# A change to a kernel

A Trainium2 kernel in raw Bass. Each change is traced through the code before it is run; then its result is given, and at the end why.

## The inputs

The reference program's inputs, by name, type and shape:

~~~text
x: float32 [8, 128, 128]
ctx_768: float32 [8, 128, 96]
mask_BxS_bf1: bool [8, 128]
mask_BxS2_bf1: bool [8, 128]
mask_BxS2_bk0: bool [8, 128]
L0_attn_Wq: float32 [128, 1024]
L0_attn_Wk: float32 [128, 1024]
L0_attn_Wv: float32 [128, 1024]
L0_attn_Wo: float32 [1024, 128]
L0_xattn_Wq: float32 [128, 512]
L0_xattn_Wk: float32 [96, 512]
L0_xattn_Wv: float32 [96, 512]
L0_xattn_Wout: float32 [512, 128]
L0_xattn_bout: float32 [128]
L0_ffn_router_w: float32 [8, 128]
L0_ffn_w1: float32 [8, 128, 512]
L0_ffn_b1: float32 [8, 512]
L0_ffn_w2: float32 [8, 512, 128]
L0_ffn_b2: float32 [8, 128]
L1_attn_Wq: float32 [16, 128, 64]
L1_attn_Wk: float32 [16, 128, 64]
L1_attn_Wv: float32 [16, 128, 64]
L1_attn_proj_w: float32 [128, 1024]
L1_attn_proj_b: float32 [128]
L1_xattn_Wq: float32 [128, 128]
L1_xattn_Wk: float32 [96, 128]
L1_xattn_Wv: float32 [96, 128]
L1_xattn_W_film_in: float32 [128, 256]
L1_xattn_b_film_in: float32 [256]
L1_xattn_W_film_out: float32 [128, 256]
L1_xattn_b_film_out: float32 [256]
L1_xattn_g_norm_in: float32 [128]
L1_xattn_b_norm_in: float32 [128]
L1_xattn_g_norm_out: float32 [128]
L1_xattn_b_norm_out: float32 [128]
L1_xattn_g_ffn: float32 [128]
L1_xattn_b_ffn: float32 [128]
L1_xattn_W1: float32 [128, 512]
L1_xattn_b1: float32 [512]
L1_xattn_W2: float32 [512, 128]
L1_xattn_b2: float32 [128]
L1_xattn_log_dt: float32 [128]
L1_xattn_A_re: float32 [128, 64]
L1_xattn_A_im: float32 [128, 64]
L1_xattn_C_re: float32 [128, 64]
L1_xattn_C_im: float32 [128, 64]
L1_xattn_D_skip: float32 [128]
L1_xattn_mod_gate: float32 []
L1_ffn_wqkv: float32 [2, 128, 1536]
L1_ffn_q_scale: float32 [2, 64]
L1_ffn_k_scale: float32 [2, 64]
L1_ffn_wo: float32 [2, 512, 128]
L1_ffn_ln_g: float32 [2, 128]
L1_ffn_ln_b: float32 [2, 128]
L1_ffn_w1: float32 [2, 128, 682]
L1_ffn_b1: float32 [2, 682]
L1_ffn_w2: float32 [2, 341, 128]
L1_ffn_b2: float32 [2, 128]
L2_attn_Wq: float32 [128, 128]
L2_attn_bq: float32 [128]
L2_attn_Wk: float32 [128, 128]
L2_attn_bk: float32 [128]
L2_attn_Wv: float32 [128, 128]
L2_attn_bv: float32 [128]
L2_attn_Wo: float32 [128, 128]
L2_attn_bo: float32 [128]
L2_attn_rel_k_emb: float32 [257, 8]
L2_attn_rel_v_emb: float32 [257, 8]
L2_xattn_Wq: float32 [128, 128]
L2_xattn_Wk: float32 [96, 128]
L2_xattn_Wv: float32 [96, 128]
L2_xattn_Wo: float32 [128, 128]
L2_ffn_gate_w: float32 [128, 8]
L2_ffn_w1: float32 [8, 128, 512]
L2_ffn_w2: float32 [8, 512, 128]
L3_attn_Wq_down: float32 [128, 1024]
L3_attn_Wk_down: float32 [128, 1024]
L3_attn_Wv_down: float32 [128, 1024]
L3_attn_Wq_up_c: float32 [64, 4]
L3_attn_Wq_up_e: float32 [64, 4]
L3_attn_Wk_up_c: float32 [64, 4]
L3_attn_Wk_up_e: float32 [64, 4]
L3_attn_Wv_up: float32 [64, 8]
L3_attn_Wc: float32 [128, 128]
L3_xattn_ln_x_g: float32 [96]
L3_xattn_ln_x_b: float32 [96]
L3_xattn_ln_l_g: float32 [128]
L3_xattn_ln_l_b: float32 [128]
L3_xattn_qn_g: float32 [64]
L3_xattn_kn_g: float32 [64]
L3_xattn_Wq: float32 [128, 128]
L3_xattn_Wkv: float32 [256, 96]
L3_xattn_Wlkv: float32 [256, 128]
L3_xattn_Wo: float32 [128, 128]
L3_xattn_bo: float32 [128]
L3_ffn_w_g: float32 [128, 8]
L3_ffn_c_fc: float32 [8, 128, 512]
L3_ffn_c_proj: float32 [8, 512, 128]
~~~

## The kernel

This version passes the check below. Parts that the changes do not touch are left out, as marked.

~~~python
import itertools
from contextlib import ExitStack
import numpy as np
import concourse.bass as bass
from concourse import mybir
LAYERS = (0, 1, 2, 3, 4, 5, 6, 7, 8, 9, 10, 11)
ALU = mybir.AluOpType
ACT = mybir.ActivationFunctionType
F32 = mybir.dt.float32
BF16 = mybir.dt.bfloat16
AX_X = mybir.AxisListType.X
ds = bass.ds
P = 128
B = 8
# ... lines 15 to 17 left out
BANK = 512
# ... lines 19 to 21 left out
    def __init__(self, sem, names, base=0):
        self.sem, self.names, self.now, self.base = sem, list(names), 0, base
# ... lines 24 to 42 left out
    def at(self, name, it=0):
        place = self.names.index(name)
        if isinstance(it, int) and it == self.last_turn:
            place -= sum(n in self.left_out for n in self.names[:place])
        return (it + 1) * len(self.names) + (self.base + place + 1)
# ... lines 48 to 59 left out
    def count(self, name):
        if name not in self.counts:
            self.counts[name] = Count(self.sem(name))
        self.counts[name].base = self.counts[name].raised
        return self.counts[name]
    def loop_marks(self, name, names, loops):
        count = self.count(name)
# ... lines 67 to 77 left out
        for _ in range(n):
# ... lines 79 to 81 left out
        for _ in range(n):
# ... lines 83 to 93 left out
        self.tensor, self.at = tensor, 0
# ... lines 95 to 106 left out
def layer_l0_xattn(core, tag, w):
    nc, ps, norm = core.nc, core.ps, NormInBlock(core, ready=2)
    next_norm = NormInBlock(core, earlier=norm)
    H, K = 8, 64
    CH = H * K // P
# ... lines 112 to 123 left out
    (ones_set, x_out, biased, filled, emptied, scores, tops, shifted, turned, exped, valued, inverse, normed, added) = (
        core.count(n) for n in (
            "ones_set", "x_out", "x_biased", "bank_filled", "bank_emptied", "attn_scores", "attn_tops", "attn_shifted",
            "attn_turned", "attn_exped", "attn_valued", "attn_inverse", "attn_normed", "attn_added"))
    TURNS = range(-1, B + 2)
    first = [("k", 0, 0), ("q", 0, 0), ("q", 0, 1)] + [("k", 0, i) for i in range(1, CH)]
# ... lines 130 to 306 left out
        self.sem, self.raised, self.base = sem, 0, 0
    def up(self, by=1):
        self.raised += by
        return by
    def at(self, n, by=1):
        return self.base + (n + 1) * by
class NormInBlock:
    EVENTS = ("stats", "aggr", "eps", "rstd", "xn", "turned")
    def __init__(self, core, src=None, out=None, earlier=None, ready=0):
        self.core, self.nc, self.ready = core, core.nc, ready
# ... lines 317 to 331 left out
        nc, core, half = self.nc, self.core, B // 2
# ... lines 333 to 342 left out
        core, half = self.core, B // 2
# ... lines 344 to 356 left out
        core, half = self.core, B // 2
# ... lines 358 to 369 left out
class SmallHeads:
# ... lines 371 to 373 left out
    def __init__(self, core, c, wo, more=None, o=None):
        self.core, self.nc, self.wo = core, core.nc, wo
# ... lines 376 to 436 left out
    def pe_back(self, pe, b, bank):
# ... lines 438 to 440 left out
        t.then_inc(self.back.sem, self.back.up())
# ... lines 442 to 482 left out
    def dve_norm(self, dve, b, bank):
        dve.wait_ge(self.back.sem, self.back.at(b))
# ... lines 485 to 530 left out
def layer_l2_xattn(core, tag, w):
    nc, ps, norm = core.nc, core.ps, NormInBlock(core, ready=1)
# ... lines 533 to 538 left out
        core.count(n) for n in ("ones_set", "keys_made", "values_made", "keys_out", "keys_read",
                                                "keys_out1", "values_out", "x_out", "queries_made", "queries_out"))
    keys_dve = core.count("moved")
    half = lambda h: slice(h * BANK, h * BANK + BANK)
    made = lambda bank: ps[bank][:, :].rearrange("p (b h d) -> p b h d", b=4, h=16)
    with nc.Block(tag, no_gpsimd_drain=True) as block:
# ... lines 545 to 594 left out
        def _(act):
# ... lines 596 to 607 left out
            for h in range(2):
                act.wait_ge(values_made.sem, values_made.at(h))
                nc.scalar.copy(sm.values_in(h), made(2 + h)).then_inc(values_out.sem, values_out.up())
# ... lines 611 to 632 left out
def layer_l3_attn(core, tag, w):
    nc, ps, norm = core.nc, core.ps, NormInBlock(core, ready=1)
    ahead = NormTwice(core, core.xn, earlier=norm)
    c = Carve(core.scratch)
    down = [w.take(8, P) for _ in range(3)]
# ... lines 638 to 643 left out
    (ones_set, eff_made, eff_out, x_out, made, rotated, k_summed, q_summed, keys_out, values_made, values_out) = (
        core.count(n) for n in ("ones_set", "eff_made", "eff_out", "x_out", "made", "rotated",
                                                "k_summed", "q_summed", "keys_out", "values_made", "values_out"))
# ... lines 647 to 651 left out
    with nc.Block(tag, no_gpsimd_drain=True) as block:
# ... lines 653 to 671 left out
        def _(pe):
            def effective(n):
                width = (32, 32, 16)[n]
# ... lines 675 to 678 left out
            def project(h, n):
                nc.tensor.matmul(ps[MADE_BANKS[h][n]][:, :], ORDER[n], core.xnT[:, half(h)], start=True, stop=True) \
                    .then_inc(made.sem, made.up())
# ... lines 682 to 761 left out
        def _(dve):
            norm.dve(dve)
            def rotate(h, n):
                name, table = (("k", cos), ("ks", sin), ("q", cos), ("qs", sin))[n]
                dve.wait_ge(made.sem, made.at(4 * h + n))
# ... lines 767 to 792 left out
class Route:
    BANK_OF_SCORES = 7
    def __init__(self, core, tag, c, w):
        self.core, self.nc, self.tag = core, core.nc, tag
# ... lines 797 to 799 left out
        self.picks, self.before = [c.take(B, 8) for _ in range(2)], [c.take(B, 8) for _ in range(2)]
# ... lines 801 to 803 left out
        at = 64 * n
# ... lines 805 to 807 left out
    def pe(self, pe):
        for b in range(B):
            mm = self.nc.tensor.matmul(self.scores()[:, b * 8:(b + 1) * 8], self.core.xnT[:, b * P:(b + 1) * P], self.wr,
                                       start=True, stop=True)
        mm.then_inc(self.scored.sem, self.scored.up())
# ... lines 813 to 837 left out
class RouteToPlaces(Route):
    CAP = int(2 * 1.25 * B * P // 8)
    CAP += CAP % 2
    FIRST, LAST = 2, 7
    TILES = -(-(LAST - FIRST) * CAP // P)
# ... lines 843 to 857 left out
        self.spots, self.row, self.given = c.take(2 * B, n), c.take(2 * B), c.take(2 * B)
        self.cleared, self.placed, self.sourced = (core.count(f"route_{n}") for n in ("cleared", "chosen", "gates"))
# ... lines 860 to 864 left out
    def pe_counts(self, pe, k):
# ... lines 866 to 868 left out
        mm = nc.tensor.matmul(counts, ones, self.before[k].rearrange("p b e -> p (b e)"), start=False, stop=(k == 0))
        if k == 1:
            mm = nc.tensor.matmul(self.by_batch(counts), ones, self.before[0][:, B - 1:B, :].broadcast_to([P, B, 8]),
                                  start=False, stop=True)
        mm.then_inc(self.counted.sem, self.counted.up())
# ... lines 874 to 919 left out
    def dve_given(self, dve):
# ... lines 921 to 924 left out
        nc.vector.tensor_reduce(self.given, self.spots, AX_X, ALU.add).then_inc(self.sourced.sem, self.sourced.up())
def expert_beside(buffer, width, e):
    at = width + 2 * BANK * e
    return buffer[:, at:at + BANK], buffer[:, at + BANK:at + 2 * BANK]
def mixture(core, tag, c, buffer, w1, w2, act_func, route, aside=None):
    nc, ps, x, norm = core.nc, core.ps, core.x, NormInBlock(core, ready=2)
    other = None if aside is None else NormInBlock(core, aside, aside, earlier=norm)
    ahead = NormInBlock(core, earlier=norm if other is None else other)
    E, HC = 8, 4
    UNITS, COUNTS_AT, ASIDE_AT = 2 * E, 2, 4
    UP_BANKS, Y_BANKS = (0, 1, 2, 3), (4, 5, 6)
    beside = [expert_beside(buffer, core.width[tag], e) for e in range(2)]
    wa, wb = [a for a, _ in beside], [b.rearrange("p (c d) -> p c d", c=HC) for _, b in beside]
    hT = [c.take(HC, BANK) for _ in range(2)]
    half = lambda h: slice(h * BANK, h * BANK + BANK)
    x_out, up_made, up_out, down_made, added = (core.count(n) for n in (
        "x_out", "expert_up", "expert_act", "expert_down", "expert_added"))
    loads = [core.count(f"expert_weights{s}") for s in range(2)]
    with nc.Block(tag, no_gpsimd_drain=True) as block:
        @block.sync
        def _(sp):
            for e in range(2, E):
                sp.wait_ge(down_made.sem, down_made.at(2 * (e - 2) + 1))
                load = loads[e % 2]
                sp.dma_start(wa[e % 2], w1[e]).then_inc(load.sem, load.up(16))
                sp.dma_start(wb[e % 2].rearrange("p c d -> p (c d)"), w2[e]).then_inc(load.sem, load.up(16))
# ... lines 951 to 960 left out
        def _(pe):
            def up(u):
                e, h = u // 2, u % 2
                if h == 0 and e < 2:
                    pe.wait_ge(core.expert_ahead[e], 32 * (EXPERTS_AHEAD.index(tag) + 1))
                elif h == 0:
                    pe.wait_ge(loads[e % 2].sem, loads[e % 2].at(e // 2 - 1, 32))
                for i in range(HC):
                    if u > 0:
                        pe.wait_ge(up_out.sem, up_out.at((u - 1) * HC + i))
                    nc.tensor.matmul(ps[UP_BANKS[i]][:, :], wa[e % 2][:, i * P:(i + 1) * P], core.xnT[:, half(h)],
                                     start=True, stop=True).then_inc(up_made.sem, up_made.up())
            def down(u):
                e, h = u // 2, u % 2
                pe.wait_ge(up_out.sem, up_out.at(u * HC + HC - 1))
                if u >= 3:
                    pe.wait_ge(added.sem, added.at(u - 3))
                for t in range(4):
                    for i in range(HC):
                        mm = nc.tensor.matmul(ps[Y_BANKS[u % 3]][:, t * P:(t + 1) * P], hT[h][:, i, t * P:(t + 1) * P],
                                              wb[e % 2][:, i, :], start=(i == 0), stop=(i == HC - 1))
                mm.then_inc(down_made.sem, down_made.up())
# ... lines 983 to 989 left out
            for u in range(1, UNITS + 1):
                if u < UNITS:
                    up(u)
                if u == COUNTS_AT:
                    route.pe_counts(pe)
                if u > 0:
                    down(u - 1)
            core.keep_clock(UP_BANKS[0], 1)
        @block.scalar
        def _(act):
            act.wait_ge(norm.turned.sem, norm.half(norm.turned, 0))
            nc.scalar.copy(core.xnT[:, half(0)], ps[Y_BANKS[0]][:, :]).then_inc(x_out.sem, x_out.up())
            core.load_table(act_func)
            for u in range(UNITS):
                if u == 1:
                    core.load_table(ACT.Exp)
                    route.act(act)
                    core.load_table(act_func)
                if u >= 2:
                    act.wait_ge(down_made.sem, down_made.at(u - 2))
                for i in range(HC):
                    act.wait_ge(up_made.sem, up_made.at(u * HC + i))
                    nc.scalar.activation(hT[u % 2][:, i, :], ps[UP_BANKS[i]][:, :], act_func) \
                        .then_inc(up_out.sem, up_out.up())
        @block.vector
        def _(dve):
# ... lines 1016 to 1018 left out
            nc.vector.tensor_copy(core.xnT[:, half(1)], ps[Y_BANKS[1]][:, :]).then_inc(x_out.sem, x_out.up())
            route.dve(dve)
            dve.wait_ge(route.done.sem, route.done.at(0))
            for u in range(UNITS):
                if u == ASIDE_AT and other is not None:
                    other.dve(dve)
                dve.wait_ge(down_made.sem, down_made.at(u))
                if u >= 2:
                    dve.wait_ge(added.sem, added.at(u - 2))
                for t in range(4):
                    b = u % 2 * 4 + t
                    v = nc.vector.scalar_tensor_tensor(
                        out=x[:, b, :], in0=ps[Y_BANKS[u % 3]][:, t * P:(t + 1) * P],
                        scalar=route.gates[:, u // 2, b:b + 1], in1=x[:, b, :], op0=ALU.mult, op1=ALU.add)
# ... lines 1033 to 1036 left out
def pe_logits(core, pe, tag, wr, done):
    pe.wait_ge(*core.w_loaded[tag])
    for b in range(B):
        mm = core.nc.tensor.matmul(core.ps[0][:, b * 8:(b + 1) * 8], core.xnT[:, b * P:(b + 1) * P], wr,
                                   start=True, stop=True)
    mm.then_inc(done.sem, done.up())
# ... lines 1043 to 1070 left out
def layer_l3_ffn(core, tag, w, w1, w2):
    nc, ps, x, norm = core.nc, core.ps, core.x, NormInBlock(core, out=core.rows[:, :, 0:D], ready=2)
    E, HC = 8, 4
    c = Carve(core.scratch)
    route = RouteToPlaces(core, tag, c, w)
    CAP, FIRST, LAST, TILES = route.CAP, route.FIRST, route.LAST, route.TILES
    dense = lambda experts: [(e, h) for e in experts for h in range(2)]
    jobs = dense(range(FIRST)) + [(LAST, 0)] + [(e, None) for e in range(FIRST, LAST)] + [(LAST, 1)]
# ... lines 1079 to 1084 stand in the diff
    wa = [a for a, _ in beside] + [wa_rest[:, e, :] for e in range(E - 2)]
    wb = [b.rearrange("p (c d) -> p c d", c=HC) for _, b in beside] + [wb_rest[:, e] for e in range(E - 2)]
    hT = [c.take(HC, BANK) for _ in range(2)]
    taken, takenT = c.take(TILES, D + 1), c.take(TILES * P)
    made, back, sent = c.take(TILES, D), c.take(2 * B, D), c.take(TILES)
    assert c.at <= SCRATCH - B * (D + 1)
    half = lambda h: slice(h * BANK, h * BANK + BANK)
    flat = lambda ap: ap.rearrange("p a b -> p (a b)")
    groups = [slice(g, min(g + 4, TILES)) for g in range(0, TILES, 4)]
    x_out, up_made, up_out, down_made, added, filled, emptied = (core.count(n) for n in (
        "x_out", "expert_up", "expert_act", "expert_down", "expert_added", "bank_filled", "bank_emptied"))
    load, summed = core.count("experts_loaded"), core.count("rows_summed")
# ... lines 1097 to 1103 stand in the diff
        t = s * CAP // P
        if s % 2:
            return [(0, HALF, t, HALF), (HALF, P, t + 1, 0), (HALF + P, P, t + 2, 0)]
        return [(0, P, t, 0), (P, P, t + 1, 0), (2 * P, HALF, t + 2, 0)]
    with nc.Block(tag, no_gpsimd_drain=True) as block:
        @block.sync
        def _(sp):
            for first, last in ((2, 5), (5, 8)):
                to, rest = slice(first - 2, last - 2), slice(first, last)
# ... lines 1113 to 1115 left out
            for n, count in enumerate((4, 4, 8)):
                sp.wait_ge(put[n].sem, put[n].at(0, 16 * count))
            for g, tiles in enumerate(groups):
                sp.dma_start(taken[:, tiles, :], core.taken_dram[tiles.start * P:tiles.stop * P, :]
                             .rearrange("(t p) d -> p t d", p=P)).then_inc(fetched[g].sem, fetched[g].up(16))
            sp.wait_ge(stored.sem, stored.at(0, 16 * TILES))
            for h in range(2):
                for k in range(2):
                    first = 1 + (B * k + 4 * h) * P
                    sp.dma_start(back[:, B * k + 4 * h:B * k + 4 * h + 4, :],
                                 core.made_dram[first:first + 4 * P, :].rearrange("(t p) d -> p t d", p=P)) \
                        .then_inc(returned[2 * h + k].sem, returned[2 * h + k].up(16))
            for h in range(2):
                four = slice(4 * h, 4 * h + 4)
                sp.wait_ge(summed.sem, summed.at(2 * h + 1))
                sp.dma_start(core.out[:, four, :], x[:, four, :]).then_inc(core.stored, 16)
        @block.gpsimd
        def _(pool):
            route.pool(pool)
# ... lines 1135 to 1137 left out
            nc.gpsimd.tensor_scalar(core.rows[:, :, D], route.tokens, 1.0, None, ALU.mult).then_inc(named.sem, named.up())
# ... lines 1139 to 1142 left out
            for k in range(2):
                pool.wait_ge(route.placed.sem, route.placed.at(k))
# ... lines 1145 to 1147 left out
                        pool.wait_ge(named_again.sem, named_again.at(b // 4))
                    to = put[2 if k else b // 4]
                    nc.gpsimd.indirect_dma_start(core.taken_dram, bass.IndirectOffsetOnAxis(core.places[:, n:n + 1], 0),
                                                 core.rows[:, b, :], None).then_inc(to.sem, to.up(16))
            pool.wait_ge(to_send.sem, to_send.at(0))
# ... lines 1153 to 1159 stand in the diff
        def _(pe):
            def up(j, chunks=range(HC)):
                e, h = jobs[j]
                if e < 2:
                    pe.wait_ge(core.expert_ahead[e], 32 * (EXPERTS_AHEAD.index(tag) + 1))
                else:
                    pe.wait_ge(load.sem, load.at(0, 64))
                tokens = takenT[:, (e - FIRST) * CAP:(e - FIRST) * CAP + CAP] if h is None else core.xnT[:, half(h)]
                for i in chunks:
                    if j > 0:
                        pe.wait_ge(up_out.sem, up_out.at((j - 1) * HC + i))
                    nc.tensor.matmul(ps[UP_BANKS[i]][:, 0:N(j)], wa[e][:, i * P:(i + 1) * P], tokens,
                                     start=True, stop=True).then_inc(up_made.sem, up_made.up())
            def down(j):
                e, h = jobs[j]
                pe.wait_ge(up_out.sem, up_out.at(j * HC + HC - 1))
# ... lines 1176 to 1185 stand in the diff
                if g == 0:
                    pe.wait_ge(route.done.sem, route.done.at(0))
                elif g == 1:
                    pe.wait_ge(added.sem, added.at(A - 3))
                else:
# ... lines 1191 to 1194 left out
            norm.pe(pe, 0, Y_BANKS[0])
            pe.wait_ge(x_out.sem, x_out.at(0))
            up(0, range(2))
            norm.pe(pe, 1, Y_BANKS[1])
# ... lines 1199 to 1201 left out
            route.pe(pe)
            for j in range(1, A):
                up(j)
                if j < 3:
                    route.pe_counts(pe, j - 1)
                down(j - 1)
            down(A - 1)
            turn(0)
            turn(1)
# ... lines 1211 to 1221 stand in the diff
            act.wait_ge(norm.turned.sem, norm.half(norm.turned, 0))
            nc.scalar.copy(core.xnT[:, half(0)], ps[Y_BANKS[0]][:, :]).then_inc(x_out.sem, x_out.up())
            core.load_table(ACT.Gelu)
            def empty(g):
                act.wait_ge(filled.sem, filled.at(g))
# ... lines 1227 to 1229 left out
            for j in range(len(jobs)):
                if j == 1:
                    core.load_table(ACT.Exp)
                    route.act(act)
                    core.load_table(ACT.Gelu)
                if j == A:
                    empty(0)
                    empty(1)
                if j in (A + 1, A + 2):
                    empty(1 + j - A)
                if j >= 2:
                    act.wait_ge(down_made.sem, down_made.at(j - 2))
                for i in range(HC):
# ... lines 1243 to 1254 stand in the diff
                    half_at, full_at = (0, P) if (j - A) % 2 else (2 * P, 0)
                    nc.vector.tensor_copy(flat(made[:, full_tile:full_tile + 2, :]), bank[:, full_at:full_at + 2 * P])
                    v = nc.vector.tensor_copy(made[part:part + HALF, half_tile, :],
                                              bank[part:part + HALF, half_at:half_at + P])
                else:
                    if j >= 2:
                        dve.wait_ge(added.sem, added.at(j - 2 if j < A else 3))
                    for t in range(4):
                        b = 4 * h + t
                        v = nc.vector.scalar_tensor_tensor(
# ... lines 1265 to 1279 stand in the diff
                nc.vector.tensor_scalar(column, column, float(B * P), None, ALU.add) \
                    .then_inc(named_again.sem, named_again.up())
            norm.dve(dve)
            dve.wait_ge(norm.turned.sem, norm.half(norm.turned, 1))
            dve.wait_ge(x_out.sem, x_out.at(0))
            nc.vector.tensor_copy(core.xnT[:, half(1)], ps[Y_BANKS[1]][:, :]).then_inc(x_out.sem, x_out.up())
            route.dve(dve)
            dve.wait_ge(route.done.sem, route.done.at(0))
# ... lines 1288 to 1290 left out
            for j in range(1, A):
                add(j)
            route.dve_given(dve)
            for g in range(4):
                dve.wait_ge(fetched[g].sem, fetched[g].at(0, 16))
            route.link(nc.vector.scalar_tensor_tensor(out=sent, in0=taken[:, :, D], scalar=0.5, in1=route.idle,
                                                      op0=ALU.is_lt, op1=ALU.mult))
            route.link(nc.vector.tensor_tensor(sent, sent, taken[:, :, D], ALU.add))
            nc.vector.tensor_copy(core.sources[:, :], sent).then_inc(to_send.sem, to_send.up())
            for j in range(A, len(jobs)):
                add(j)
# ... lines 1302 to 1309 stand in the diff
    CAP = int(P * 2.0 / E) + 1
    N = B * CAP
    PARTS = ((0, 3), (3, 6), (6, 8))
    c = Carve(core.scratch)
    wr, b1, b2, tri, order = w.take(E), w.take(E, HC), w.take(E), w.take(P), w.take(CAP)
    placed, scored = w.take(B, E, CAP), w.take(B, E, CAP)
    given = [w.take(B, P)[0:CAP * (last - first)] for first, last in PARTS]
    wa, wb = c.take(E, HC * P), c.take(E, HC, D)
    taken, yT = c.take(E, B, CAP), c.take(B, E, CAP)
    hT = [c.take(HC, N) for _ in range(2)]
# ... lines 1320 to 1322 left out
    UP_BANKS, DOWN_BANKS, TURN_BANK, OUT_BANKS = (0, 1, 2), (3, 4), 5, (6, 7)
    half = lambda h: slice(h * BANK, h * BANK + BANK)
    flat = lambda ap: ap.rearrange("p a b -> p (a b)")
    (chain, logits_done, shifted, exp_done, ready, turned, chosen, back, masked, counted, x_out, found,
     weighed, gathered, copied, up, gelu, down, down_out, filled, emptied, spread, added) = (
        core.count(n) for n in (
            "route_chain", "route_logits", "route_shifted", "route_exp", "route_by_token", "route_by_expert",
            "route_chosen", "route_gates", "route_picks", "route_counts", "x_out", "attn_tops",
            "attn_shifted", "attn_scores", "qk_out", "attn_projected", "attn_exped", "attn_valued", "attn_outs",
            "bank_filled", "bank_emptied", "attn_turned", "attn_added"))
    weights_loaded = [core.count(f"expert_weights{n}") for n in range(2)]
    turns = [("given", k, h) for k in range(3) for h in range(2)] + [("out", k, h) for k in range(3) for h in range(2)]
    at = {1: {0: turns[0], 1: turns[1]}, 2: {0: turns[2], 1: turns[3]}, 3: {0: turns[4], 1: turns[5]},
          5: {0: turns[6], 1: turns[7]}, 7: {0: turns[8], 1: turns[9]}, 9: {0: turns[10], 1: turns[11]}}
    spread_at = {6: 0, 8: 1, 10: 2}
    with nc.Block(tag, no_gpsimd_drain=True) as block:
        @block.sync
        def _(sp):
            for n in range(2):
                four, load = slice(4 * n, 4 * n + 4), weights_loaded[n]
                sp.dma_start(wa[:, four, :], w1[four].rearrange("e p f -> p e f")).then_inc(load.sem, load.up(16))
                sp.dma_start(wb[:, four].rearrange("p e c d -> p e (c d)"), w2[four].rearrange("e p f -> p e f")) \
                    .then_inc(load.sem, load.up(16))
        @block.gpsimd
        def _(pool):
            for h in range(2):
                norm.pool(pool, h)
            pool.wait_ge(weighed.sem, weighed.at(3))
            conv_kernels(core, pool, 2)
        @block.tensor
        def _(pe):
# ... lines 1354 to 1367 left out
            nc.tensor.transpose(ps[1][0:64, 0:P], flat(prob), core.ident[:, :]).then_inc(turned.sem, turned.up())
            core.keep_clock(2, 2)
            pe.wait_ge(chosen.sem, chosen.at(0))
            nc.tensor.transpose(ps[2][:, 0:64], left, core.ident[0:64, 0:64]).then_inc(back.sem, back.up())
            pe.wait_ge(masked.sem, masked.at(0))
            nc.tensor.matmul(ps[3][:, 0:64], tri, flat(mask), start=True, stop=True).then_inc(counted.sem, counted.up())
# ... lines 1374 to 1383 left out
            def turn(task):
# ... lines 1385 to 1388 left out
                first, last = PARTS[k]
                if kind == "given":
                    pe.wait_ge(weighed.sem, weighed.at(2 * h + 1))
                else:
                    pe.wait_ge(down_out.sem, down_out.at(last - 1))
# ... lines 1394 to 1398 left out
            for e in range(E + 3):
# ... lines 1400 to 1420 left out
                if 1 <= e <= E:
# ... lines 1422 to 1427 left out
                    m.then_inc(down.sem, down.up())
# ... lines 1429 to 1431 left out
        def _(act):
# ... lines 1433 to 1442 left out
            for e in range(E):
                if e >= 2:
                    act.wait_ge(down.sem, down.at(e - 2))
# ... lines 1446 to 1451 left out
        def _(dve):
# ... lines 1453 to 1467 left out
            dve.wait_ge(back.sem, back.at(0))
            nc.vector.tensor_copy(flat(mask), ps[2][:, 0:64]).then_inc(masked.sem, masked.up())
# ... lines 1470 to 1477 left out
            for n in range(B // 2):
                dve.wait_ge(found.sem, found.at(n))
                nc.vector.tensor_tensor(spots[1][:, by_two(n), :], spots[0][:, by_two(n), :], spread_out(prob, n),
                                        ALU.mult).then_inc(weighed.sem, weighed.up())
# ... lines 1482 to 1492 left out
            for e in range(E + 2):
                if e in at:
                    empty(at[e][0])
                if 1 <= e <= E:
                    dve.wait_ge(down.sem, down.at(e - 1))
# ... lines 1498 to 1506 left out
def layer_l0_attn(core, tag, w):
    nc, ps, norm = core.nc, core.ps, NormInBlock(core)
    ahead = NormInBlock(core, earlier=norm)
    CH, K = 8, 64
    c = Carve(core.scratch)
    wqT, wo, wk, wvT = w.take(CH, P), w.take(CH, D), w.take(CH * P), w.take(CH, P)
    both = c.take(2 * CH, D)
    ek, ekT, us, gg, mm = c.take(CH, P), c.take(CH * P), c.take(CH * P), c.take(CH, D), c.take(D)
# ... lines 1515 to 1520 left out
     sums_act, heads_made, inverse, scaled, joined, joined_out, projected, added) = (
        core.count(n) for n in (
            "x_out", "keys_out1", "keys_out", "keys_made", "attn_tops", "attn_exped", "attn_turned", "qk_out",
            "exped_left", "queries_made", "queries_out", "attn_shifted", "attn_scores", "attn_inverse", "attn_normed",
            "attn_valued", "attn_outs", "attn_projected", "attn_added"))
    with nc.Block(tag, no_gpsimd_drain=True) as block:
# ... lines 1527 to 1603 left out
        def _(act):
# ... lines 1605 to 1620 left out
            for s in range(B + 1):
# ... lines 1622 to 1629 left out
                if 0 <= s - 1 < B:
                    act.wait_ge(joined.sem, joined.at(s - 1))
                    nc.scalar.copy(mm, ps[G_BANKS[0]][:, 0:D]).then_inc(joined_out.sem, joined_out.up())
# ... lines 1633 to 1677 left out
def layer_l1_attn(core, tag, w):
    nc, ps, norm = core.nc, core.ps, NormInBlock(core)
# ... lines 1680 to 1697 left out
     copied, valued, outs, added) = (
        core.count(n) for n in (
            "x_out", "bank_filled", "bank_emptied", "attn_back", "v_stored", "v_loaded0", "v_loaded1",
            "attn_scores", "attn_tops", "attn_exped", "attn_inverse", "attn_normed", "attn_turned",
            "attn_shifted", "attn_valued", "attn_outs", "attn_added"))
# ... lines 1703 to 1717 left out
    for count, names in ((emptied, [n for n in order if not by_dve(n)]), (emptied_dve, [n for n in order if by_dve(n)])):
        emptied_by.update((name, (count.sem, count.at(n))) for n, name in enumerate(names))
    def placed(u, m, src):
        dst, first, scale = (qT, 4 * (m - 4), K ** -0.5) if m < 8 else (kT, 4 * (m - 8), 1.0)
        return (dst[:, u % 2, :, :].rearrange("p s (t i) -> p s t i", i=H)[:, :, :, first:first + 4],
                src[:, :].rearrange("p (i s t) -> p s t i", i=4, t=8), scale)
    with nc.Block(tag, no_gpsimd_drain=True) as block:
# ... lines 1725 to 1739 left out
        def _(pool):
            for h in range(2):
                norm.pool(pool, h)
            for n in TURNS:
                if 0 <= n + 1 < STEPS:
                    for i in range(2):
                        part = prob[:, (n + 1) % 2, 4 * i:4 * i + 4, :]
# ... lines 1747 to 1758 left out
        def _(pe):
# ... lines 1760 to 1765 left out
            def project(u, m):
# ... lines 1767 to 1771 left out
                else:
                    weight, first = (wq, 4 * (m - 4)) if m < 8 else (wk, 4 * (m - 8))
# ... lines 1774 to 1783 left out
            for n in TURNS:
# ... lines 1785 to 1808 left out
                if 0 <= n + 2 < STEPS:
                    u, first = (n + 2) // 4, (n + 2) % 4 * 4
# ... lines 1811 to 1897 left out
        def _(dve):
# ... lines 1899 to 1903 left out
            for n in TURNS:
# ... lines 1905 to 1922 left out
                for u, m in projections(n):
                    if by_dve(("in", u, m)):
# ... lines 1925 to 1932 left out
                        else:
                            out, src, scale = placed(u, m, src)
# ... lines 1935 to 1944 left out
    def __init__(self, core, out, earlier=None, ready=0):
        super().__init__(core, out=out, earlier=earlier, ready=ready)
        self.first, self.chained = core.count("norm_first"), core.count("chained")
    def pool(self, pool, h):
        core, tt, rows = self.core, self.nc.gpsimd.tensor_tensor, slice(B // 2 * h, B // 2 * (h + 1))
# ... lines 1950 to 1961 left out
def layer_l3_xattn(core, tag, w):
    nc, ps = core.nc, core.ps
# ... lines 1964 to 1983 left out
    flat = lambda ap: ap.rearrange("p a b -> p (a b)")
# ... lines 1985 to 1989 left out
     inverse, divided, turned_out, outT, projected, added) = (
        core.count(n) for n in (
            "ones_set", "qk_turned", "keys_out1", "keys_made", "values_made", "values_out", "squared", "reduced",
            "summed", "rooted", "united", "turned_half", "keys_out", "x_out", "x_biased", "qk_made", "made_squared",
            "made_reduced", "made_clamped", "made_rooted", "added_half", "keys_read", "queries_out", "queries_made",
            "qk_out", "attn_scores", "attn_tops", "attn_shifted", "attn_turned", "attn_exped", "attn_valued",
            "attn_inverse", "attn_normed", "attn_turned_out", "attn_outT", "attn_projected", "attn_added"))
    TURNS = range(-2, STEPS + 1)
    with nc.Block(tag, no_gpsimd_drain=True) as block:
# ... lines 1999 to 2018 left out
        def _(pe):
# ... lines 2020 to 2033 left out
            def make(s):
# ... lines 2035 to 2043 left out
                t.then_inc(made.sem, made.up())
# ... lines 2045 to 2120 left out
        def _(act):
# ... lines 2122 to 2142 left out
            for s in TURNS:
# ... lines 2144 to 2150 left out
                if 0 <= s + 2 < STEPS:
                    act.wait_ge(made.sem, made.at(s + 2))
# ... lines 2153 to 2157 left out
                if s == -1:
                    for n in range(2):
                        act.wait_ge(keys_turned.sem, keys_turned.at(n))
                        nc.scalar.activation(kT[:, in_half(n), 0:P], ps[n][:, :].rearrange("p (b t) -> p b t", b=4),
                                             ACT.Copy, scale=gk).then_inc(keys_out.sem, keys_out.up())
                if 0 <= s - 1 < STEPS:
                    act.wait_ge(turned_out.sem, turned_out.at(s - 1))
                    nc.scalar.copy(flat(oT), ps[7][:, 0:2 * P]).then_inc(outT.sem, outT.up())
                if 0 <= s < STEPS:
                    for h in range(H):
                        act.wait_ge(turned.sem, turned.at(2 * s + h))
                        nc.scalar.activation(prob[:, h, :, :], ps[2 + h][:, :].rearrange("p (n t) -> p n t", n=4), ACT.Exp,
                                             scale=K ** -0.5) \
# ... lines 2171 to 2242 left out
    nc, ps, norm = core.nc, core.ps, NormInBlock(core, ready=2)
# ... lines 2244 to 2255 left out
    after = sm.shift.rearrange("p n k -> p (n k)")
# ... lines 2257 to 2272 left out
        core.count(n) for n in ("ones_set", "x_out", "queries_made", "keys_made", "values_made",
                                "queries_out", "keys_read", "keys_out", "values_out", "rel_made", "rel_out_act",
                                "rel_out_dve", "x_biased", "relv_made", "relv_turned", "relv_normed"))
# ... lines 2276 to 2490 left out
def layer_l1_ffn(core, tag, w):
# ... lines 2492 to 2494 left out
    CHUNKS = len(WIDTHS)
# ... lines 2496 to 2498 left out
    GATED_BANKS, DOWN_BANK = (((0, 1), (2, 3), (0, 1)), ((2, 3), (6, 7), (2, 3))), (5, 1)
# ... lines 2500 to 2508 left out
    gl, hT = c.take(2, BANK), [c.take(CHUNKS, BANK) for _ in range(2)]
# ... lines 2510 to 2523 left out
    flat = lambda ap: ap.rearrange("p b d -> p (b d)")
# ... lines 2525 to 2537 left out
    with nc.Block(tag, no_gpsimd_drain=True) as block:
        @block.gpsimd
        def _(pool):
# ... lines 2541 to 2569 left out
            def add_bias(d, h):
                pool.wait_ge(xn_made.sem, xn_made.at(2 * (8 * d + 4 * h + 3) + 1))
                part = res[:, in_half(h), :]
                nc.gpsimd.tensor_tensor(part, part, b2[d].unsqueeze(1).broadcast_to([P, B // 2, D]), ALU.add) \
                    .then_inc(biased.sem, biased.up())
                if d == DEPTH - 1:
                    pool.wait_ge(biased.sem, biased.at(DEPTH + 2 * h))
                    xs = core.x[:, in_half(h), :]
                    nc.gpsimd.tensor_tensor(xs, xs, part, ALU.add).then_inc(biased.sem, biased.up())
            for d in range(DEPTH):
                for s in range(-2, B):
# ... lines 2581 to 2585 left out
                    if s + 2 < B:
                        pool.wait_ge(summed.sem, summed.at(g + 2))
# ... lines 2588 to 2595 left out
        def _(pe):
# ... lines 2597 to 2692 left out
            def up(d, h, i):
                n, m = chunk_at(d, h, i), WIDTHS[i]
                if n >= 2:
                    pe.wait_ge(gated.sem, gated.at(n - 2))
                pe.wait_ge(taken.sem, taken.at(hand_at(d, (5, 8)[h])))
                for part in range(2):
                    mm = nc.tensor.matmul(ps[GATED_BANKS[h][i][part]][0:m, :],
                                          w1[d][:, part * HID + i * P:part * HID + i * P + m], xn2T[:, half(h)],
                                          start=True, stop=True)
                mm.then_inc(up_made.sem, up_made.up())
            def down(d, h):
                pe.wait_ge(gated.sem, gated.at(chunk_at(d, h, CHUNKS - 1)))
                for t in range(4):
                    for i, m in enumerate(WIDTHS):
                        mm = nc.tensor.matmul(ps[DOWN_BANK[h]][:, t * P:(t + 1) * P], hT[h][0:m, i, t * P:(t + 1) * P],
                                              w2[d][0:m, i, :], start=(i == 0), stop=(i == CHUNKS - 1))
                mm.then_inc(down_made.sem, down_made.up())
# ... lines 2710 to 2713 left out
            for d in range(DEPTH):
# ... lines 2715 to 2751 left out
                last = 8 * d + 7
# ... lines 2753 to 2765 left out
        def _(act):
# ... lines 2767 to 2790 left out
            def scale(g):
# ... lines 2792 to 2811 left out
            for d in range(DEPTH):
# ... lines 2813 to 2848 left out
                last = 8 * d + 7
# ... lines 2850 to 2863 left out
        def _(dve):
# ... lines 2865 to 2934 left out
            for d in range(DEPTH):
# ... lines 2936 to 2975 left out
                last = 8 * d + 7
# ... lines 2977 to 3027 left out
def conv_kernels(core, pool, part):
    nc, s = core.nc, core.ssm
    N, R, S = SSM, TAPS, SEGMENTS
# ... lines 3031 to 3094 left out
def top_attention(core, tag, c, spare, toe, wq, wk, wv, film, film_bias, gate, g_in, b_in, u, scale_out, shift_out):
# ... lines 3096 to 3120 left out
    LAST = B - 1
    TURNS = range(-1, B + 2)
    FILM_BANKS = (4, 5, 6)
    with nc.Block(tag, no_gpsimd_drain=True) as block:
# ... lines 3125 to 3134 left out
        def _(pool):
# ... lines 3136 to 3147 left out
            for h in range(2):
                norm.wait_xn(pool, B // 2 * h + B // 2 - 1)
                part = u[:, in_half(h), :]
# ... lines 3151 to 3247 left out
        def _(act):
# ... lines 3249 to 3264 left out
            def take_film(b, n):
                bank = ps[FILM_BANKS[b % 3]]
                scale, shift = ((film_in[:, 0, :], film_in[:, 1, :]), (scale_out[:, b, :], shift_out[:, b, :]))[n]
# ... lines 3268 to 3329 left out
        def _(dve):
# ... lines 3331 to 3355 left out
            step, last = Link(dve, last_steps), e_left[LAST % 2]
# ... lines 3357 to 3370 left out
def state_space_out(core, tag, c, toe, u, scale_out, shift_out, w1, w2, b1, b2, gf, bf, g_out, b_out):
    nc, ps = core.nc, core.ps
    GROUPS, HC = D // 16, 4
# ... lines 3374 to 3759 left out
~~~

## The check

Each version is built for the chip and then run in the instruction-level simulator with its race detector on. The run must end, and the outputs must be finite and agree with the reference within bounds. A version can fail by a data race, a semaphore race, a deadlock, NaN or inf, wrong values, a read of memory that it has not written, or a refusal by the build. The simulator fills memory that was never written with NaN and refuses most reads of bytes that still belong to an earlier tile. The race detector takes semaphore waits and drains, with what follows from them, as order. Queue order serves between TensorE's matmuls and transposes, except in the row-tile case below; on another engine it does not order a compute instruction's write after an earlier compute instruction's read, whatever the distance. It also counts as data races, when nothing orders them, two engines on one PSUM bank and 32-partition quadrant, reads included; two matmuls from different row tiles of one tiling mode into one bank and quadrant; and two Pool instructions in which different Q7 cores both read or both write the same 16 partitions, the cores being counted from each operand's start partition. A wait on an engine's compute instruction covers its earlier compute instructions. Most reads of SBUF or PSUM bytes last written under another tensor's name are refused, padding included.

## Change 1, to the kernel above

~~~diff
--- before.py
+++ after.py
@@ -1079,6 +1079,7 @@
     A, Z = 2 * FIRST + 1, 2 * FIRST + 1 + LAST - FIRST
     UP_BANKS, Y_BANKS = (0, 1, 2, 3), (4, 5, 6)
     TURN_BANKS = (7, Y_BANKS[A % 3], 7, 7)
+    PART_BANKS = (Y_BANKS[(Z - 1) % 3], 7, Y_BANKS[(Z - 2) % 3])
     HALF = P // 2
     wa_rest, wb_rest = c.take(E - 2, HC * P), c.take(E - 2, HC, D)
     beside = [expert_beside(w.tensor, core.width[tag], e) for e in range(2)]
@@ -1097,7 +1098,8 @@
     put, stored = [core.count(f"rows_put{n}") for n in range(3)], core.count("rows_stored")
     fetched = [core.count(f"rows_fetched{g}") for g in range(4)]
     returned = [core.count(f"rows_returned{n}") for n in range(4)]
-    named, named_again, to_send = (core.count(n) for n in ("rows_named", "rows_named_again", "rows_to_send"))
+    named, named_again, to_send, part_made, part_out, weighed = (core.count(n) for n in (
+        "rows_named", "rows_named_again", "rows_to_send", "part_made", "part_out", "rows_weighed"))
     N = lambda j: BANK if jobs[j][1] is not None else CAP
     def pieces(j):
         s = j - A
@@ -1153,7 +1155,10 @@
             for t in range(TILES):
                 last = min((t * P + P - 1) // CAP, LAST - FIRST - 1)
                 n = min(P, (LAST - FIRST) * CAP - t * P)
-                pool.wait_ge(added.sem, added.at(A + last))
+                if last == LAST - FIRST - 1 and t < TILES - 1:
+                    pool.wait_ge(part_out.sem, part_out.at(t - pieces(Z - 1)[0][2]))
+                else:
+                    pool.wait_ge(added.sem, added.at(A + last))
                 nc.gpsimd.indirect_dma_start(core.made_dram, bass.IndirectOffsetOnAxis(core.sources[0:n, t:t + 1], 0),
                                              made[0:n, t, :], None).then_inc(stored.sem, stored.up(16))
         @block.tensor
@@ -1176,10 +1181,16 @@
                 if j >= 3:
                     pe.wait_ge(added.sem, added.at(j - 3))
                 for n, (t, width, _, part) in enumerate([(P * t, P, 0, 0) for t in range(4)] if h is not None else pieces(j)):
+                    out = ps[Y_BANKS[j % 3]][part:part + width, n * P:(n + 1) * P]
+                    if j == Z - 1:
+                        out = ps[PART_BANKS[n]][0:width, 0:P]
+                        if n == 2:
+                            pe.wait_ge(added.sem, added.at(j - 1))
                     for i in range(HC):
-                        mm = nc.tensor.matmul(ps[Y_BANKS[j % 3]][part:part + width, n * P:(n + 1) * P],
-                                              hT[j % 2][:, i, t:t + width], wb[e][:, i, :],
+                        mm = nc.tensor.matmul(out, hT[j % 2][:, i, t:t + width], wb[e][:, i, :],
                                               start=(i == 0), stop=(i == HC - 1))
+                    if j == Z - 1 and n < 2:
+                        mm.then_inc(part_made.sem, part_made.up())
                 mm.then_inc(down_made.sem, down_made.up())
             def turn(g):
                 pe.wait_ge(fetched[g].sem, fetched[g].at(0, 16))
@@ -1211,11 +1222,13 @@
             for j in range(A, len(jobs) + 1):
                 if j < Z:
                     pe.wait_ge(emptied.sem, emptied.at(((j - A + 1) * CAP - 1) // (4 * P)))
+                if j == Z:
+                    down(j - 1)
                 if j < len(jobs):
                     up(j)
                 if j in (A, A + 1):
                     turn(2 + j - A)
-                if j > A:
+                if j > A and j != Z:
                     down(j - 1)
         @block.scalar
         def _(act):
@@ -1243,12 +1256,27 @@
                     act.wait_ge(up_made.sem, up_made.at(j * HC + i))
                     nc.scalar.activation(hT[j % 2][:, i, 0:N(j)], ps[UP_BANKS[i]][:, 0:N(j)], ACT.Gelu) \
                         .then_inc(up_out.sem, up_out.up())
+            act.wait_ge(route.sourced.sem, route.sourced.at(0))
+            for h in range(2):
+                act.wait_ge(returned[2 * h + 1].sem, returned[2 * h + 1].at(0, 16))
+                for n in range(B + 4 * h, B + 4 * h + 4):
+                    nc.scalar.activation(back[:, n, :], back[:, n, :], ACT.Copy, scale=route.given[:, n:n + 1]) \
+                        .then_inc(weighed.sem, weighed.up())
         @block.vector
         def _(dve):
             def add(j):
                 e, h = jobs[j]
+                bank = ps[Y_BANKS[j % 3]]
+                if j == Z - 1:
+                    for n, (_, width, tile, _) in enumerate(pieces(j)):
+                        if n < 2:
+                            dve.wait_ge(part_made.sem, part_made.at(n))
+                        else:
+                            dve.wait_ge(down_made.sem, down_made.at(j))
+                        nc.vector.tensor_copy(made[0:width, tile, :], ps[PART_BANKS[n]][0:width, 0:P]) \
+                            .then_inc(*((part_out.sem, part_out.up()) if n < 2 else (added.sem, added.up())))
+                    return
                 dve.wait_ge(down_made.sem, down_made.at(j))
-                bank = ps[Y_BANKS[j % 3]]
                 if h is None:
                     _, _, half_tile, part = pieces(j)[0 if (j - A) % 2 else 2]
                     full_tile = pieces(j)[1][2] - (0 if (j - A) % 2 else 1)
@@ -1265,15 +1293,16 @@
                             out=x[:, b, :], in0=bank[:, t * P:(t + 1) * P], scalar=route.gates[:, e, b:b + 1],
                             in1=x[:, b, :], op0=ALU.mult, op1=ALU.add)
                 v.then_inc(added.sem, added.up())
-            def take_back(h, k):
-                dve.wait_ge(returned[2 * h + k].sem, returned[2 * h + k].at(0, 16))
-                if k == 1:
-                    dve.wait_ge(summed.sem, summed.at(2 * h))
+            def take_back(h):
+                half_of = lambda ap, first: flat(ap[:, first + 4 * h:first + 4 * h + 4, :])
+                dve.wait_ge(returned[2 * h].sem, returned[2 * h].at(0, 16))
                 for b in range(4 * h, 4 * h + 4):
-                    n = B * k + b
-                    v = nc.vector.scalar_tensor_tensor(out=x[:, b, :], in0=back[:, n, :], scalar=route.given[:, n:n + 1],
+                    v = nc.vector.scalar_tensor_tensor(out=x[:, b, :], in0=back[:, b, :], scalar=route.given[:, b:b + 1],
                                                        in1=x[:, b, :], op0=ALU.mult, op1=ALU.add)
                 v.then_inc(summed.sem, summed.up())
+                dve.wait_ge(summed.sem, summed.at(2 * h))
+                dve.wait_ge(weighed.sem, weighed.at(4 * h + 3))
+                nc.vector.tensor_tensor(half_of(x, 0), half_of(x, 0), half_of(back, B), ALU.add)                     .then_inc(summed.sem, summed.up())
             def name_again(h):
                 dve.wait_ge(put[h].sem, put[h].at(0, 64))
                 column = core.rows[:, 4 * h:4 * h + 4, D]
@@ -1302,8 +1331,7 @@
             dve.wait_ge(route.sourced.sem, route.sourced.at(0))
             dve.wait_ge(added.sem, added.at(Z))
             for h in range(2):
-                for k in range(2):
-                    take_back(h, k)
+                take_back(h)
 def layer_l0_ffn(core, tag, w, w1, w2):
     nc, ps, norm = core.nc, core.ps, NormInBlock(core, ready=2)
     E, HC = 8, 4
~~~

### Trace

1. The diff, hunk by hunk.
- Hunk 1: adds `PART_BANKS`, three PSUM banks.
- Hunk 2: adds counts `part_made`, `part_out`, `weighed`.
- Hunk 3: the Pool scatter of `made` waits on `part_out` for some tiles instead of `added`.
- Hunk 4: `down(Z-1)` writes its pieces to `PART_BANKS[n]`, adds a wait on `added`, and increments `part_made`.
- Hunk 5: `down(Z-1)` moves ahead of `up(Z)`.
- Hunk 6: ScalarE scales `back[:, 8:16]` in place by `route.given` and increments `weighed`. VectorE `add(Z-1)` becomes three copies into `made`.
- Hunks 7 and 8: `take_back(h)` handles both k, and adds the scaled rows with one `tensor_tensor`.

2. Constants. CAP = int(2·1.25·8·128/8) = 320. FIRST = 2, LAST = 7, TILES = ceil(1600/128) = 13. Jobs 0–3 are dense, 4 is (7,0), 5–9 are routed, 10 is (7,1). A = 5, Z = 10, len(jobs) = 11. `PART_BANKS` = (Y[9%3], 7, Y[8%3]) = (4, 7, 6). `pieces(9)`: s = 4, even, t = 1280//128 = 10, giving (0,128,10,0), (128,128,11,0), (256,64,12,0). Every `part` is 0, so `[0:width]` matches the old partitions.

3. PE order after hunk 5: up5, turn2; up6, turn3, down5; up7, down6; up8, down7; up9, down8; at j = 10 down9, then up10; at j = 11 down10. Each `down` runs once and in rising order, so `down_made.at(j)` keeps its meaning. `add(9)` raises `added` once, on its third copy, so `added.at(j)` keeps its meaning too.

4. Does the earlier down9 deadlock? It waits `up_out.at(39)`. ScalarE job 9 needs `down_made.at(7)` and up9, both issued earlier on PE. Piece 2 waits `added.at(8)`. `add(8)` needs `down_made.at(8)`, and down8 precedes down9. up10 waits `up_out.at(36+i)`, already met. ScalarE job 10 writes hT[0] after `down_made.at(8)`, while down9 reads hT[1]. No cycle forms.

5. Bank 4, piece 0. The last user was job 6 (6%3 = 0). `pe.wait_ge(added.sem, added.at(j - 3))` gives `added.at(6)`, which orders the write after the read. VectorE reads bank 4 after `part_made.at(0)`, and PE then writes banks 7 and 6 only, followed by banks 0–3 and bank 5 (job 10, 10%3 = 1). The read is free of PE traffic.

6. Bank 7, piece 1. The earlier writers are `turn(0)`, `turn(2)`, `turn(3)`, read by ScalarE in `empty(g)`. Is `empty(3)` ordered before the write? The printed wait `emptied.at(((j - A + 1) * CAP - 1) // (4 * P))` gives 319//512 = 0, 639//512 = 1, 959//512 = 1, 1279//512 = 2, and at j = 9 1599//512 = 3. PE waits `emptied.at(3)` before up9, so before down9. The route's score bank 7 was finished at `route.done.at(0)` in `turn(0)`. The VectorE read of bank 7 follows `part_made.at(1)`, which follows that same wait, so ScalarE and VectorE do not meet there.

7. Bank 6, piece 2. Job 8 used it (8%3 = 2). `if n == 2: pe.wait_ge(added.sem, added.at(j - 1))` is `added.at(8)`, carried by the last copy of `add(8)`, which covers its earlier copies. `TURN_BANKS[1]` = Y[5%3] = 6 was emptied at g = 1, covered by `emptied.at(3)`. The read waits `down_made.at(9)`. Each piece is its own group with `start=(i == 0)` in its own bank, so no first-matmul clearing touches another open group.

8. Increments on one matmul. For n = 0, 1 the last `mm` takes `part_made`. After the loop `mm` is piece 2's last matmul and takes `down_made` only. No instruction carries two increments.

9. Next use of these banks. What follows this block is left out; the block boundary is unchanged. VectorE itself waits `added.at(Z)` before `take_back`, and that covers the three copies.

10. Pool scatter. `last` = min((128t+127)//320, 4): t = 9 gives 1279//320 = 3; t = 10 gives 1407//320 = 4; t = 11 gives 4; t = 12 gives min(5,4) = 4. So t = 10 waits `part_out.at(0)`, t = 11 waits `part_out.at(1)`, and t = 12 waits `added.at(9)`. Do other jobs write tile 10? `pieces(8)`: s = 3, t = 960//128 = 7, tiles 7 (upper half), 8, 9. Tile 10 is wholly piece 0, tile 11 wholly piece 1. Tile 12 has n = 1600 − 1536 = 64 rows, exactly `made[0:64, 12, :]`. The scatter of tile 10 reads while VectorE writes tile 11: disjoint SBUF bytes. `part_out` rises twice from VectorE only, `part_made` twice from PE only.

11. ScalarE scaling. `route.given` is written by `tensor_reduce(...).then_inc(self.sourced...)`, and `act.wait_ge(route.sourced.sem, route.sourced.at(0))` orders the read. `given` has 2·B = 16 columns, and n runs 8–11 and 12–15. The SP load for (h, k = 1) writes `back[:, 8+4h : 12+4h]` and raises `returned[2h+1]`, the semaphore ScalarE waits on at 16. Each activation touches its own row `n`, so neighbours do not overlap. A per-partition scale on `ACT.Copy` resembles `scale=gk` in `layer_l3_xattn`, whose definition is left out; the Trainium skill, "ScalarE: Activation LUTs", allows scale as a `[128,1]` pointer operand and places copy in every table set. A builder refusal is not shown by any printed line.

12. `.at()` values depend on `base` fixed at `core.count`, not on trace order, so `weighed.at(3)` = base+4 and `weighed.at(7)` = base+8 match the eight increments, all from ScalarE. Three new semaphore names are added; the total in use cannot be formed from the printed lines.

13. `take_back(0)`: four `scalar_tensor_tensor` on x[0:4], after `added.at(10)` and `returned[0]`, raise `summed` to 1. `summed.at(0)` orders the following read and write of x[0:4]; `weighed.at(3)` orders the read of back[8:12]. The add raises `summed` to 2 = `summed.at(1)`, on which SP stores half 0. `take_back(1)` writes x[4:8], disjoint from that store, raises to 3 = `summed.at(2)`, waits `weighed.at(7)`, and raises to 4 = `summed.at(3)`. Is the wait at value 3 ambiguous? All increments come from VectorE, and the fourth is issued after the wait. The removed wait on `returned[2h+1]` is inherited through ScalarE's `weighed`.

14. Values and shapes. Before: x += back[b]·given[b], then x += back[8+b]·given[8+b]. After: the same terms, with the second product stored in `back` first; at most one extra rounding. `flat` on four whole rows of `x` and `back` gives 4·D columns each, both starting at partition 0. `x[:, four, :]` whole rows need a contiguous layout to merge; the allocation of `x` is left out, and the padded D+1 layout belongs to `core.rows`, not `x`.

15. Deadlock through the tail. ScalarE's new waits come after all its activations. `returned` needs `stored` at 16·13, which needs `added.at(9)` and `part_out`, none depending on `weighed`. The chain is acyclic.

16. Weighing. No fault follows from the printed lines. The riskiest new access is the matmul into bank 7, closed by `emptied.at(3)` at j = 9; next is bank 6, closed by `added.at(j - 1)`. Residual risk lies in unseen lines: the semaphore budget, the Copy scale operand, and the body of `empty`. The forecast is a pass.

Verdict before the run: it passes the check (chance of passing: 85 in 100).

### Result

The version passed the check.

## Why change 1 passed

A near version failed with a data race:

~~~text
PsumBankConflict: PSUM bank conflict (core 0): DVE READ(bank) and the earlier PE WRITE(bank) both use PSUM bank 4, partitions 0-31, and nothing orders them: the earlier instruction is PE instruction #5153 and engine DVE is only synchronized with PE instructions through #5149.
Prior Instruction I-13817 :  PE Matmult out=[dt.float32@bank_set+2176:[[4096, 128], [1, 128]]] in=[dt.float32@scratch_set+7488:[[25088, 128], [1, 128]], dt.float32@scratch_set+11840:[[25088, 128], [1, 128]]] start_tensor_calc=False stop_tensor_calc=True tile_size=(128, 128) tile_position=(0, 0)  update:S[part_made]++1
[cut]
~~~

From that version to this one:

~~~diff
--- before.py
+++ after.py
@@ -1080,4 +1080,5 @@
     UP_BANKS, Y_BANKS = (0, 1, 2, 3), (4, 5, 6)
     TURN_BANKS = (7, Y_BANKS[A % 3], 7, 7)
+    PART_BANKS = (Y_BANKS[(Z - 1) % 3], 7, Y_BANKS[(Z - 2) % 3])
     HALF = P // 2
     wa_rest, wb_rest = c.take(E - 2, HC * P), c.take(E - 2, HC, D)
@@ -1155,5 +1156,5 @@
                 last = min((t * P + P - 1) // CAP, LAST - FIRST - 1)
                 n = min(P, (LAST - FIRST) * CAP - t * P)
-                if last == LAST - FIRST - 1:
+                if last == LAST - FIRST - 1 and t < TILES - 1:
                     pool.wait_ge(part_out.sem, part_out.at(t - pieces(Z - 1)[0][2]))
                 else:
@@ -1181,7 +1182,11 @@
                     pe.wait_ge(added.sem, added.at(j - 3))
                 for n, (t, width, _, part) in enumerate([(P * t, P, 0, 0) for t in range(4)] if h is not None else pieces(j)):
+                    out = ps[Y_BANKS[j % 3]][part:part + width, n * P:(n + 1) * P]
+                    if j == Z - 1:
+                        out = ps[PART_BANKS[n]][0:width, 0:P]
+                        if n == 2:
+                            pe.wait_ge(added.sem, added.at(j - 1))
                     for i in range(HC):
-                        mm = nc.tensor.matmul(ps[Y_BANKS[j % 3]][part:part + width, n * P:(n + 1) * P],
-                                              hT[j % 2][:, i, t:t + width], wb[e][:, i, :],
+                        mm = nc.tensor.matmul(out, hT[j % 2][:, i, t:t + width], wb[e][:, i, :],
                                               start=(i == 0), stop=(i == HC - 1))
                     if j == Z - 1 and n < 2:
@@ -1269,6 +1274,6 @@
                         else:
                             dve.wait_ge(down_made.sem, down_made.at(j))
-                        nc.vector.tensor_copy(made[0:width, tile, :], bank[0:width, n * P:(n + 1) * P]) \
-                            .then_inc(part_out.sem, part_out.up())
+                        nc.vector.tensor_copy(made[0:width, tile, :], ps[PART_BANKS[n]][0:width, 0:P]) \
+                            .then_inc(*((part_out.sem, part_out.up()) if n < 2 else (added.sem, added.up())))
                     return
                 dve.wait_ge(down_made.sem, down_made.at(j))
~~~

The exposed place is `add(Z - 1)`, where VectorE now copies a piece out of PSUM on `part_made.at(n)` while TensorE is still inside `down(Z - 1)`. The rule, which the message applies to bank 4, partitions 0-31, is stated by the Trainium skill, "PSUM — Partial Sum Buffer": two engines on one bank and quadrant collide even on different columns.

The near version left all three pieces in `ps[Y_BANKS[j % 3]]`, which is bank 4 for j = 9. The message shows a DVE read of bank 4 synchronized with PE through #5149, unordered against #5153, I-13817, a `stop_tensor_calc=True` matmul that raises `part_made`. Its output offset 2176 = 4·512 + 128 is piece 1, four matmuls (HC) later. The reader's instruction is cut from the message, but the code identifies it: #5149 is the last matmul of piece 0, and the copy of piece 0, on columns 0–127, waits only on `part_made.at(0)`. Before the change, the shared bank was safe because `add` waited on `down_made.at(j)`, after all pieces.

The passing version keeps the early copies and gives each piece its own bank: `out = ps[PART_BANKS[n]][0:width, 0:P]`, banks (4, 7, 6). The borrowed banks are freed first. Bank 6, job 8's, is covered by `pe.wait_ge(added.sem, added.at(j - 1))`. Bank 7 is covered by `emptied.at(3)`, since 1599 // 512 = 3 at j = 9. Bank 4 is covered by `added.at(j - 3)`. The other differing lines move the third copy's increment from `part_out` to `added` and make tile 12 wait on it; the message does not concern them. The chip was not run.

The trace in hindsight. Step 5 decided it: bank 4 is read after `part_made.at(0)` while PE moves to banks 7 and 6. Steps 6 and 7 closed the borrowed banks. Step 16 ranked bank reuse as riskiest without naming the separation of pieces as what makes the early copies safe.

Step 6 rested on the left-out bodies of `turn` and `empty`, and its `route.done.at(0)` claim on left-out route lines. Step 9 rested on an unseen block boundary, step 11 on the unseen `gk`, step 14 on the unseen layout of `x`. The pass settles, for build and simulator only, the semaphore budget, the pointer scale on `ACT.Copy`, and the merge in `flat`.

To carry over. When a change lets an engine copy part of a matmul result out of PSUM before the later pieces are finished, check that those pieces go to another bank or quadrant, or that TensorE waits for the copy before it writes them, since disjoint columns do not separate them. For each bank borrowed for that purpose, find the wait that orders the new write after its last reader.
